# A change to a kernel

A Trainium2 kernel in raw Bass. Each change is traced through the code before it is run; then its result is given, and at the end why.

## The inputs

The reference program's inputs, by name, type and shape:

~~~text
x: float32 [8, 256, 256]
ctx_768: float32 [8, 120, 192]
L0_xattn_W_proj: float32 [192, 256]
L0_xattn_b_proj: float32 [256]
L0_xattn_g_state: float32 [256]
L0_xattn_beta_state: float32 [256]
L0_xattn_g_input: float32 [256]
L0_xattn_beta_input: float32 [256]
L0_xattn_g_out: float32 [256]
L0_xattn_beta_out: float32 [256]
L0_xattn_W_u: float32 [512, 256]
L0_xattn_b_u: float32 [256]
L0_xattn_W_r: float32 [512, 256]
L0_xattn_b_r: float32 [256]
L0_xattn_W_n: float32 [512, 256]
L0_xattn_b_n: float32 [256]
L1_xattn_ln1_g: float32 [256]
L1_xattn_ln1_b: float32 [256]
L1_xattn_a1_Wq: float32 [256, 1024]
L1_xattn_a1_Wk: float32 [256, 1024]
L1_xattn_a1_Wv: float32 [256, 1024]
L1_xattn_a1_Wo: float32 [1024, 256]
L1_xattn_a1_bo: float32 [256]
L1_xattn_ln2_g: float32 [256]
L1_xattn_ln2_b: float32 [256]
L1_xattn_a2_Wq: float32 [256, 1024]
L1_xattn_a2_Wk: float32 [192, 1024]
L1_xattn_a2_Wv: float32 [192, 1024]
L1_xattn_a2_Wo: float32 [1024, 256]
L1_xattn_a2_bo: float32 [256]
L1_xattn_ln3_g: float32 [256]
L1_xattn_ln3_b: float32 [256]
L1_xattn_ff_Wp: float32 [256, 2048]
L1_xattn_ff_bp: float32 [2048]
L1_xattn_ff_Wo: float32 [1024, 256]
L1_xattn_ff_bo: float32 [256]
~~~

## The kernel

This version passes the check below. Parts that the changes do not touch are left out, as marked.

~~~python
from collections import namedtuple
from contextlib import ExitStack
import concourse.bass as bass
from concourse import mybir
F32 = mybir.dt.float32
F32R = mybir.dt.float32r
ALU = mybir.AluOpType
ACT = mybir.ActivationFunctionType
AX = mybir.AxisListType
B, S, D = 8, 256, 256
SC, DC = 120, 192
HEADS, DH = 16, 64
PAIRS = HEADS // 2
FF = 1024
KT = D // 128
NT = S // 128
EPS = 1e-5
L0B = 2
L0T = L0B * NT
CH = 1024
STAGES = 4
VW = 3 * DH
PCOLS = ["L0_xattn_g_state", "L0_xattn_beta_state", "L0_xattn_g_input", "L0_xattn_beta_input",
         "L0_xattn_b_u", "L0_xattn_b_r", "L0_xattn_b_n", "L0_xattn_b_proj",
         "L1_xattn_ln1_g", "L1_xattn_ln1_b", "L1_xattn_ln2_g", "L1_xattn_ln2_b",
         "L1_xattn_ln3_g", "L1_xattn_ln3_b"]
NPC = KT * len(PCOLS) + 2 * FF // 128
ROWS = ["L0_xattn_b_proj", "L0_xattn_g_out", "L0_xattn_beta_out", "L1_xattn_a1_bo", "L1_xattn_a2_bo", "L1_xattn_ff_bo"]
WSETS = [["L0_xattn_W_proj", "L0_xattn_W_r", "L0_xattn_W_u", "L0_xattn_W_n"],
# ... lines 30 to 32 left out
KTILES = {"L0_xattn_W_proj": 2, "L0_xattn_W_r": 4, "L0_xattn_W_u": 4, "L0_xattn_W_n": 4,
# ... lines 34 to 36 left out
NCOL = {w: D if w.startswith("L0") or w.endswith("Wo") else 2 * FF if w.endswith("Wp") else HEADS * DH for w in KTILES}
WIDTH = {w: KTILES[w] * NCOL[w] for w in KTILES}
WCHUNKS = [-(-sum(WIDTH[w] for w in ws) // CH) for ws in WSETS]
HALF = CH // 2
AT = {"L0_xattn_W_proj": 0, "L0_xattn_W_r": 512, "L0_xattn_W_u": 1536, "L0_xattn_W_n": 2560,
# ... lines 42 to 53 left out
UNITS = [whole(0, c, c * CH) for c in range(4)] \
# ... lines 55 to 62 left out
FFN = Phase(3, 0, "L1_xattn_ln3_g", "L1_xattn_ln3_b", "L1_xattn_ff_bo", "L1_xattn_ff_Wo")
STEPS = 2 * B * PAIRS
def phase_of(b):
    return (A1, A2, FFN)[b // B]
def products_until(b, g):
    if b < B:
        return PAIRS * b + g + 1
    return PAIRS * B + 6 * (b - B) + (2, 2, 3, 3, 5, 5, 6, 6)[g]
def key_product(b, c):
    return PAIRS * B + 6 * (b - B) + (1, 4)[c]
def query_product(b, c):
    return PAIRS * B + 6 * (b - B) + (2, 3, 5, 6)[c]
def value_product(b, c):
    if b < B:
        return 4 * b + (1, 3, 2, 4)[c]
    return 4 * B + 2 * (b - B) + c + 1
def values_until(b, g):
    return value_product(b, g // 4 + (2 if b < B else 0))
def build(nc, x, ctx_p, weights, params, rows, ident_in, x1_dram, x2_dram, x3_dram, out):
    es = ExitStack()
    with es:
        def sb(name, shape, dt=F32, where=es):
            return where.enter_context(nc.sbuf_tensor(name, shape, dt))
        def sem(name):
            return es.enter_context(nc.semaphore(name))
        WH = sb("w_hi", [128, 8 * CH], F32R)
        WL = sb("w_lo", [128, 8 * CH], F32R)
# ... lines 90 to 92 left out
        ident = sb("ident", [128, 128])
# ... lines 94 to 103 left out
        ones = sb("ones", [128, S])
# ... lines 105 to 154 left out
        with ExitStack() as l1:
# ... lines 156 to 162 left out
            with ExitStack() as att:
                qkh = sb("qkT_hi", [128, PAIRS, 2, S], F32R, where=att)
                qkl = sb("qkT_lo", [128, PAIRS, 2, S], F32R, where=att)
                vh = sb("v_hi", [128, NT, PAIRS * VW], F32R, where=att)
                vl = sb("v_lo", [128, NT, PAIRS * VW], F32R, where=att)
                p = sb("p", [128, 2, 2, NT * S], where=att)
                pTh = sb("pT_hi", [128, 2, 2, NT * S], F32R, where=att)
                pTl = sb("pT_lo", [128, 2, 2, NT * S], F32R, where=att)
                negmax = sb("negmax", [128, 2, NT, 2], where=att)
                expsum = sb("expsum", [128, 2, NT, 2], where=att)
                rs = sb("rsum", [128, 2, NT * 2], where=att)
                rsw = sb("rsum_wide", [128, 2, NT, 2 * DH], where=att)
                rT = sb("rsumT", [128, S], where=att)
                of = sb("oT", [128, S], where=att)
                oh = sb("oT_hi", [128, PAIRS, S], F32R, where=att)
                ol = sb("oT_lo", [128, PAIRS, S], F32R, where=att)
                cin = sb("ctx_in", [SC, D], where=att)
# ... lines 180 to 187 left out
        bank = [es.enter_context(nc.psum_tensor(f"bank{i}", [128, 512], F32)) for i in range(8)]
# ... lines 189 to 192 left out
        zeros_ready = sem("zeros_ready")
# ... lines 194 to 203 left out
        y = {n: sem("l1_" + n) for n in (
            "in", "xb", "stats", "rstd", "xhat", "hT", "h_full", "h_hi", "h_split", "out", "stored", "c_in", "cT",
            "cT_hi", "cT_lo", "qk", "qk_hi", "qk_lo", "v", "v_hi", "v_lo", "scores", "negmax", "exp", "rsum",
            "rsum_wide", "pT", "pT_hi", "pT_lo", "o", "rT_copied", "o_norm", "o_hi", "o_lo", "wo", "up", "gelu", "glu",
            "f_hi", "f_lo", "down")}
        NI = B // L0B
        def wcols(name, kt, lo_col, n):
            a = AT[name] + kt * NCOL[name] + lo_col
            return WH[:, a:a + n], WL[:, a:a + n]
        def load_weights(sp, first, last):
            for n in range(first, last):
                if n >= STAGES:
                    sp.wait_ge(w_ready, n - STAGES + 1)
                for i, (c, col) in enumerate(UNITS[n].src):
                    sp.dma_start(stage[:, n % STAGES, i, :], weights[c][:, col:col + HALF]).then_inc(staged[n % STAGES], 16)
        def unit_of(buf, n):
            u = UNITS[n]
            part = buf[:, u.at:u.at + u.width].rearrange("p (a n) -> p a n", a=2)
            return part[:, :, u.half * HALF:(u.half + 1) * HALF]
        def weights_hi(act, n):
            act.wait_ge(staged[n % STAGES], 32 * (n // STAGES + 1))
            src, dst = stage[:, n % STAGES, :, :], unit_of(WH, n)
            if UNITS[n].scaled:
                nc.scalar.mul(dst, src, DH ** -0.5).then_inc(w_hi_ready, 1)
            else:
                nc.scalar.copy(dst, src).then_inc(w_hi_ready, 1)
        def weights_lo(dve, n):
            dve.wait_ge(staged[n % STAGES], 32 * (n // STAGES + 1))
            dve.wait_ge(w_hi_ready, n + 1)
            src, dst, hi = stage[:, n % STAGES, :, :], unit_of(WL, n), unit_of(WH, n).bitcast(F32)
            if UNITS[n].scaled:
                nc.vector.scalar_tensor_tensor(out=dst, in0=src, scalar=DH ** -0.5, in1=hi,
                                               op0=ALU.mult, op1=ALU.subtract).then_inc(w_ready, 1)
            else:
                nc.vector.tensor_tensor(dst, src, hi, ALU.subtract).then_inc(w_ready, 1)
        def v_bank(b, c):
            return bank[7 if b < B or c == 0 else 3]
        def v_rows(b):
            return 128 if b < B else SC
        def v_src(b, c):
            return v_bank(b, c)[0:v_rows(b), :].rearrange("p (g e d) -> p g e d", g=4, e=2)
        def v_dst(buf, b, c):
            half = slice(c % 2 * 4 * VW, (c % 2 + 1) * 4 * VW)
            return buf[0:v_rows(b), c // 2, half].rearrange("p (g s d) -> p g s d", g=4, s=3)[:, :, 0:3:2, :]
        def first_c():
            return bank[4][:, :].rearrange("p (k n) -> p k n", k=KT)[:, :, 0:L0B * SC]
        def first_tokT():
            return bank[4][:, :].rearrange("p (k n) -> p k n", k=KT)[:, :, 0:L0B * SC]
        def c_src():
            return bank[7][:, :].rearrange("p (k n) -> p k n", k=KT)[:, :, 0:SC]
        def k_bank(b, c):
            return bank[3 if c == 1 or b == B else 7]
        def k_src(b, c, e):
            return k_bank(b, c)[e * DH:(e + 1) * DH, 0:4 * SC].rearrange("p (g n) -> p g n", g=4)
        def k_dst(buf, c, e):
            return buf[e * DH:(e + 1) * DH, 4 * c:4 * c + 4, e * SC:(e + 1) * SC]
        def q_bank(b, c):
            return bank[7 if c == 0 and b == B else 3]
        def q_src(b, c):
            return q_bank(b, c)[:, :].rearrange("p (g n) -> p g n", g=2)
        def qk_src():
            return bank[3][:, :].rearrange("p (a n) -> p a n", a=2)
        def score_bank(G, e):
            return bank[(2 * G + e) % 3 if G < STEPS // 2 else G % 3]
# ... lines 268 to 271 left out
        def cols_of(G):
            return S if G < STEPS // 2 else SC
        def apart(engine):
            engine.sem_inc(passed, 1)
# ... lines 276 to 280 left out
            def batches(dram, first, n):
                return dram[bass.ds(first, n), :, :].rearrange("b (t p) d -> p (b t) d", p=128)
# ... lines 283 to 351 left out
        def _(pool):
# ... lines 353 to 359 left out
            def state_scale(it):
                scale_and_shift(rstdx, vx, nmrx, negmx, z["stats"], z["rstd"], it)
# ... lines 362 to 378 left out
            def out_scale(it):
                scale_and_shift(rstd, ve, nmr, negm, z["ostats"], z["orstd"], it)
            def routed_scale(it):
                scale_and_shift(rstd2, ve2, nmr2, negm2, z["rstats"], z["rrstd"], it)
# ... lines 383 to 402 left out
            def inverse_std(b):
                pool.wait_ge(y["stats"], (b + 1) * 3 * NT)
                nc.gpsimd.tensor_tensor(rstd[:, 0:NT], mv[:, 0:NT, 1], neg_half[:, 0:NT], ALU.pow
                                        ).then_inc(y["rstd"], 1)
            def add_bias(b):
                pool.wait_ge(y["in"], (b + 1) * 16)
                if b >= 2:
                    pool.wait_ge(y["out"], b - 1)
                nc.gpsimd.tensor_tensor(xb[:, b % 2, :, :], xin[:, :, :],
                                        row(phase_of(b).bias).unsqueeze(1).broadcast_to([128, NT, D]),
                                        ALU.add).then_inc(y["xb"], 1)
            def widen_sums(G):
                pool.wait_ge(y["rsum"], G + 1)
                nc.gpsimd.tensor_tensor(rsw[:, G % 2, :, :].rearrange("p t (e d) -> p (t e) d", e=2),
                                        rs[:, G % 2, :].unsqueeze(2).broadcast_to([128, NT * 2, DH]),
                                        ones[:, :].rearrange("p (n d) -> p n d", d=DH), ALU.mult
                                        ).then_inc(y["rsum_wide"], 1)
            def split_o(G):
                pool.wait_ge(y["o_norm"], G + 1)
                nc.gpsimd.tensor_tensor(oh[:, G % PAIRS, :], of[:, :], ones[:, :], ALU.mult).then_inc(y["o_hi"], 1)
                pool.wait_ge(y["o_hi"], G + 1)
                nc.gpsimd.tensor_tensor(ol[:, G % PAIRS, :], of[:, :], oh[:, G % PAIRS, :].bitcast(F32),
                                        ALU.subtract).then_inc(y["o_lo"], 1)
            def step(G):
                b, i = divmod(G, PAIRS)
                widen_sums(G)
                if i == 0:
                    inverse_std(b + 1)
                if i == 3:
                    add_bias(b + 1)
                if G >= 1:
                    split_o(G - 1)
# ... lines 435 to 445 left out
        def _(act):
# ... lines 447 to 574 left out
            def round_context(b):
                act.wait_ge(y["cT"], b - B + 1)
                nc.scalar.copy(ch[:, :, :], c_src()).then_inc(y["cT_hi"], 1)
            def softmax_pair(G):
                cols = cols_of(G)
# ... lines 580 to 587 left out
            def round_pT(G):
                r, n = (128, NT * S) if cols_of(G) == S else (SC, S)
                for e in range(2):
                    act.wait_ge(y["pT"], 2 * G + e + 1)
                    nc.scalar.copy(pTh[0:r, G % 2, e, 0:n], bank[4 + e][0:r, 0:n]).then_inc(y["pT_hi"], 1)
            def copy_rT(G):
                act.wait_ge(y["o"], G + 1)
                nc.scalar.copy(rT[:, :], bank[6][:, S:2 * S]).then_inc(y["rT_copied"], 1)
            def round_self(b, g):
                act.wait_ge(y["qk"], products_until(b, g))
                nc.scalar.copy(qkh[:, g, :, :], qk_src()).then_inc(y["qk_hi"], 1)
            def round_keys(b, c):
                act.wait_ge(y["qk"], key_product(b, c))
                for e in range(2):
                    last = nc.scalar.copy(k_dst(kdh, c, e), k_src(b, c, e))
                last.then_inc(y["qk_hi"], 1)
            def round_queries(b, c):
                act.wait_ge(y["qk"], query_product(b, c))
                nc.scalar.copy(qkh[:, 2 * c:2 * c + 2, 0, :], q_src(b, c)).then_inc(y["qk_hi"], 1)
            def round_values(b, c):
                act.wait_ge(y["v"], value_product(b, c))
                nc.scalar.copy(v_dst(vh, b, c), v_src(b, c)).then_inc(y["v_hi"], 1)
            def step_self(G):
                b, i = divmod(G, PAIRS)
                turn = b == B - 1
                if i == 4:
                    round_values(b, 1)
                if i == 5:
                    round_values(b, 3)
                if i == 6:
                    if turn:
                        round_queries(B, 0)
                    else:
                        round_values(b + 1, 0)
                if i == 7:
                    round_values(b + 1, 0 if turn else 2)
                round_pT(G)
                softmax_pair(G + 1)
                if i == 3:
                    prepare(b + 1)
                if i <= 4:
                    round_self(b, i + 3)
                elif not turn:
                    round_self(b + 1, i - 5)
                elif i == 5:
                    round_keys(B, 0)
                elif i == 6:
                    round_queries(B, 1)
                if b == 0 and i in (0, 2, 4):
                    weights_hi(act, 9 + i // 2)
                if turn and i <= 2:
                    weights_hi(act, 12 + i)
                if turn and i >= 5:
                    weights_hi(act, 10 + i)
                if G >= 1:
                    copy_rT(G - 1)
            def step_cross(G):
                b, i = divmod(G, PAIRS)
                more = b + 1 < 2 * B
                if i == 4 and more:
                    round_context(b + 1)
                if i == 5 and more:
                    round_keys(b + 1, 0)
                if i == 6 and more:
                    round_values(b + 1, 0)
                round_pT(G)
                if G + 1 < STEPS:
                    softmax_pair(G + 1)
                if i == 3:
                    prepare(b + 1)
                if i == 0:
                    round_keys(b, 1)
                if i in (1, 2):
                    round_queries(b, i + 1)
                if i == 3:
                    round_values(b, 1)
                if i in (5, 6) and more:
                    round_queries(b + 1, i - 5)
                if b == B and i in (3, 4):
                    act.wait_ge(y["wo"], B)
                    weights_hi(act, 15 + i)
                if not more and i >= 3:
                    weights_hi(act, 17 + i)
                copy_rT(G - 1)
            def feed_forward(b):
                it = b - 2 * B
                for j in range(FF // 128):
                    act.wait_ge(y["up"], it * 8 + j + 1)
                    if 8 * it + j >= 2:
                        act.wait_ge(y["glu"], it * 8 + j - 1)
                    nc.scalar.activation(gl[:, j % 2, :], bank[j % 4][:, S:2 * S], ACT.Gelu,
                                         bias=pp[:, NPC - 8 + j:NPC - 7 + j]).then_inc(y["gelu"], 1)
                    if j >= 1:
                        round_f(it, j - 1)
                    if j == 1 and it == 0:
                        copy_rT(STEPS - 1)
                        weights_hi(act, 25)
                round_f(it, FF // 128 - 1)
                if b + 1 < 3 * B:
                    prepare(b + 1)
            def round_f(it, j):
                act.wait_ge(y["glu"], it * 8 + j + 1)
                if it >= 1:
                    act.wait_ge(y["down"], 8 * (it - 1) + j + 1)
                nc.scalar.copy(fh[:, j, :], fu[:, j % 2, :]).then_inc(y["f_hi"], 1)
            act.wait_ge(z["out"], NI)
            weights_hi(act, 8)
# ... lines 695 to 709 left out
        def _(dve):
# ... lines 711 to 880 left out
            def prepare_stats(b):
                dve.wait_ge(y["in"], 16 * (b + 1))
                statistics(lambda t: xin[:, t, :], mv, NT, y["stats"], b * 3 * NT)
            def prepare_xhat(b):
                dve.wait_ge(y["rstd"], b + 1)
                normalise(lambda t: xhat[:, t, :], lambda t: xin[:, t, :], mv, rstd, NT, y["xhat"])
# ... lines 887 to 896 left out
            def context_low(b):
                dve.wait_ge(y["cT_hi"], b - B + 1)
                nc.vector.tensor_tensor(cl[:, :, :], c_src(), ch[:, :, :].bitcast(F32),
                                        ALU.subtract).then_inc(y["cT_lo"], 1)
# ... lines 901 to 917 left out
            def pT_low(G):
                r, n = (128, NT * S) if cols_of(G) == S else (SC, S)
                for e in range(2):
                    dve.wait_ge(y["pT_hi"], 2 * G + e + 1)
                    nc.vector.tensor_tensor(pTl[0:r, G % 2, e, 0:n], bank[4 + e][0:r, 0:n],
                                            pTh[0:r, G % 2, e, 0:n].bitcast(F32),
                                            ALU.subtract).then_inc(y["pT_lo"], 1)
            def normalise_o(G):
                dve.wait_ge(y["rT_copied"], G + 1)
                if G >= 1:
                    dve.wait_ge(y["o_lo"], G)
                nc.vector.tensor_tensor(of[:, :], bank[6][:, 0:S], rT[:, :], ALU.mult).then_inc(y["o_norm"], 1)
            def residual(b):
                dve.wait_ge(y["xb"], b + 1)
                dve.wait_ge(y["stored"], 16 * (b + 1))
                if b < 2 * B:
                    dve.wait_ge(y["wo"], b + 1)
                else:
                    dve.wait_ge(y["down"], 8 * (b - 2 * B + 1))
                for t in range(NT):
                    acc = bank[7][:, t * D:(t + 1) * D] if b < 2 * B else bank[7 - t][:, 0:D]
                    last = nc.vector.tensor_tensor(xo[:, t, :], acc, xb[:, b % 2, t, :], ALU.add)
                last.then_inc(y["out"], 1)
            def self_low(b, g):
                dve.wait_ge(y["qk_hi"], products_until(b, g))
                nc.vector.tensor_tensor(qkl[:, g, :, :], qk_src(), qkh[:, g, :, :].bitcast(F32),
                                        ALU.subtract).then_inc(y["qk_lo"], 1)
            def keys_low(b, c):
                dve.wait_ge(y["qk_hi"], key_product(b, c))
                for e in range(2):
                    last = nc.vector.tensor_tensor(k_dst(kdl, c, e), k_src(b, c, e), k_dst(kdh, c, e).bitcast(F32),
                                                   ALU.subtract)
                last.then_inc(y["qk_lo"], 1)
            def queries_low(b, c):
                dve.wait_ge(y["qk_hi"], query_product(b, c))
                nc.vector.tensor_tensor(qkl[:, 2 * c:2 * c + 2, 0, :], q_src(b, c),
                                        qkh[:, 2 * c:2 * c + 2, 0, :].bitcast(F32),
                                        ALU.subtract).then_inc(y["qk_lo"], 1)
            def values_low(b, c):
                dve.wait_ge(y["v_hi"], value_product(b, c))
                nc.vector.tensor_tensor(v_dst(vl, b, c), v_src(b, c), v_dst(vh, b, c).bitcast(F32),
                                        ALU.subtract).then_inc(y["v_lo"], 1)
            def step_self(G):
                b, i = divmod(G, PAIRS)
                turn = b == B - 1
                inverse_sums(G)
                row_max(G + 1)
                if i == 2 and b >= 1:
                    residual(b - 1)
                if i == 3:
                    prepare_full(b + 1, 7)
                if i == 4:
                    values_low(b, 1)
                if i == 5:
                    values_low(b, 3)
                if i == 6:
                    if turn:
                        queries_low(B, 0)
                    else:
                        values_low(b + 1, 0)
                if i == 7:
                    values_low(b + 1, 0 if turn else 2)
                pT_low(G)
                if i == 0:
                    prepare_stats(b + 1)
                if i == 1:
                    prepare_xhat(b + 1)
                if i == 3:
                    prepare_lo(b + 1)
                if i <= 4:
                    self_low(b, i + 3)
                elif not turn:
                    self_low(b + 1, i - 5)
                elif i == 5:
                    keys_low(B, 0)
                elif i == 6:
                    queries_low(B, 1)
                if b == 0 and i in (0, 2, 4):
                    weights_lo(dve, 9 + i // 2)
                if turn and i <= 2:
                    weights_lo(dve, 12 + i)
                if turn and i >= 5:
                    weights_lo(dve, 10 + i)
                if turn and i == 4:
                    zero_keys(0, G)
                if G >= 1:
                    normalise_o(G - 1)
            def step_cross(G):
                b, i = divmod(G, PAIRS)
                more = b + 1 < 2 * B
                inverse_sums(G)
                if G + 1 < STEPS:
                    row_max(G + 1)
                if i == 2:
                    residual(b - 1)
                if i == 3:
                    prepare_full(b + 1, 7)
                if i == 4 and more:
                    context_low(b + 1)
                if i == 5 and more:
                    keys_low(b + 1, 0)
                if i == 6 and more:
                    values_low(b + 1, 0)
                pT_low(G)
                if i == 0:
                    prepare_stats(b + 1)
                if i == 1:
                    prepare_xhat(b + 1)
                if i == 3:
                    prepare_lo(b + 1)
                if i == 0:
                    keys_low(b, 1)
                if i in (1, 2):
                    queries_low(b, i + 1)
                if i == 3:
                    values_low(b, 1)
                if i in (5, 6) and more:
                    queries_low(b + 1, i - 5)
                if b == B and i == 0:
                    zero_keys(1, G)
                if b == B and i in (3, 4):
                    weights_lo(dve, 15 + i)
                if not more and i >= 3:
                    weights_lo(dve, 17 + i)
                normalise_o(G - 1)
            def zero_keys(c, read):
                dve.wait_ge(y["scores"], read)
                for k_ in (kdh, kdl):
                    nc.vector.memset(k_[0:DH, 4 * c:4 * c + 4, SC:2 * SC].bitcast(F32), 0.0)
                    last = nc.vector.memset(k_[DH:128, 4 * c:4 * c + 4, 0:SC].bitcast(F32), 0.0)
                last.then_inc(zeros_ready, 1)
            def f_low(it, j):
                dve.wait_ge(y["f_hi"], it * 8 + j + 1)
                nc.vector.tensor_tensor(fl[:, j, :], fu[:, j % 2, :], fh[:, j, :].bitcast(F32),
                                        ALU.subtract).then_inc(y["f_lo"], 1)
            def feed_forward(b):
                it = b - 2 * B
                for j in range(FF // 128):
                    dve.wait_ge(y["gelu"], it * 8 + j + 1)
                    if 8 * it + j >= 2:
                        dve.wait_ge(y["f_lo"], it * 8 + j - 1)
                    nc.vector.scalar_tensor_tensor(out=fu[:, j % 2, :], in0=bank[j % 4][:, 0:S],
                                                   scalar=pp[:, NPC - 16 + j:NPC - 15 + j], in1=gl[:, j % 2, :],
                                                   op0=ALU.add, op1=ALU.mult).then_inc(y["glu"], 1)
                    if j >= 1:
                        f_low(it, j - 1)
                    if it == 0 and j == 1:
                        normalise_o(STEPS - 1)
                        weights_lo(dve, 25)
                    if it == 0 and j == 3:
                        residual(b - 1)
                    if b + 1 < 3 * B:
                        if j == 3:
                            prepare_stats(b + 1)
                        if j == 4:
                            prepare_xhat(b + 1)
                        if j == 7:
                            prepare_full(b + 1, 4)
                f_low(it, FF // 128 - 1)
                if b + 1 < 3 * B:
                    prepare_lo(b + 1)
                residual(b)
            dve.wait_ge(z["out"], NI)
            weights_lo(dve, 8)
            for v_ in (vh, vl):
                for pr in range(PAIRS):
                    last = nc.vector.memset(v_[:, :, pr * VW + DH:pr * VW + 2 * DH].bitcast(F32), 0.0)
            last.then_inc(zeros_ready, 1)
            prepare_stats(0)
            prepare_xhat(0)
            context_low(B)
# ... lines 1089 to 1103 left out
        def _(pe):
            def product(dst, terms):
                n = len(terms)
                for i, ((lh, ll), (rh, rl)) in enumerate(terms):
                    nc.tensor.matmul(dst, lh, rh, start=(i == 0), stop=False)
                    nc.tensor.matmul(dst, lh, rl, start=False, stop=False)
                    last = nc.tensor.matmul(dst, ll, rh, start=False, stop=(i == n - 1))
                return last
# ... lines 1112 to 1272 left out
            def scores(G):
                b, g = divmod(G, PAIRS)
                if 1 <= G < STEPS // 2:
                    pe.wait_ge(y["exp"], 2 * G - 1)
                if G >= STEPS // 2:
                    pe.wait_ge(y["exp"], max(STEPS, 2 * G - 4))
                pe.wait_ge(y["qk_lo"], products_until(b, g))
                if b == B and g in (0, 4):
                    pe.wait_ge(zeros_ready, 2 + g // 4)
                for t in range(NT):
                    tt = slice(t * 128, (t + 1) * 128)
                    if b < B:
                        for n, (lhs, rhs) in enumerate(((qkh, qkh), (qkh, qkl), (qkl, qkh))):
                            for e in range(2):
                                pr = slice(e * DH, (e + 1) * DH)
                                last = nc.tensor.matmul(score_bank(G, e)[:, t * S:(t + 1) * S],
                                                        lhs[pr, g, 0, tt], rhs[pr, g, 1, :],
                                                        start=(n == 0), stop=(n == 2))
                    else:
                        last = product(score_bank(G, 0)[:, t * S:t * S + 2 * SC],
                                       [((qkh[:, g, 0, tt], qkl[:, g, 0, tt]), (kdh[:, g, :], kdl[:, g, :]))])
                last.then_inc(y["scores"], 1)
            def transpose_p(G):
                cols = cols_of(G)
                for e in range(2):
                    pe.wait_ge(y["exp"], 2 * G + e + 1)
                    if G >= 1:
                        pe.wait_ge(y["pT_lo"], 2 * G + e - 1)
                    for t in range(NT):
                        for j in range(NT if cols == S else 1):
                            n = min(cols, 128)
                            last = nc.tensor.transpose(bank[4 + e][0:n, j * S + t * 128:j * S + (t + 1) * 128],
                                                       p[:, G % 2, e, t * cols + j * 128:t * cols + j * 128 + n],
                                                       ident[:, :])
                    last.then_inc(y["pT"], 1)
            def weighted_values(G):
                b, g = divmod(G, PAIRS)
                cols = cols_of(G)
                r = min(cols, 128)
                pe.wait_ge(y["rsum_wide"], G + 1)
                if G == 0:
                    pe.wait_ge(zeros_ready, 1)
                if G >= 1:
                    pe.wait_ge(y["o_norm"], G)
                for t in range(NT):
                    nc.tensor.transpose(bank[6][:, S + t * 128:S + (t + 1) * 128], rsw[:, G % 2, t, :], ident[:, :])
                terms = []
                for e in range(2):
                    for j in range(NT if cols == S else 1):
                        vc = slice(g * VW + e * DH, g * VW + e * DH + 128)
                        pc = slice(j * S, (j + 1) * S)
                        terms.append(((vh[0:r, j, vc], vl[0:r, j, vc]), (pTh[0:r, G % 2, e, pc], pTl[0:r, G % 2, e, pc])))
                pe.wait_ge(y["pT_lo"], 2 * G + 2)
                pe.wait_ge(y["v_lo"], values_until(b, g))
                product(bank[6][:, 0:S], terms).then_inc(y["o"], 1)
            def project_out(b, first, last_g):
                if first == 0:
                    if b == 2 * B - 1:
                        pe.wait_ge(y["h_full"], KT * (b + 2))
                    else:
                        pe.wait_ge(y["v_lo"], values_until(b + 1, 0))
                    if b % B == 0:
                        pe.wait_ge(w_ready, 12 if b == 0 else 20)
                for g in range(first, last_g):
                    pe.wait_ge(y["o_lo"], b * PAIRS + g + 1)
                    for t in range(NT):
                        tt = slice(t * 128, (t + 1) * 128)
                        wh, wl = wcols(phase_of(b).wo, g, 0, D)
                        dst = bank[7][:, t * D:(t + 1) * D]
                        nc.tensor.matmul(dst, oh[:, g, tt], wh, start=(g == 0 and t == 0), stop=False)
                        nc.tensor.matmul(dst, oh[:, g, tt], wl, start=False, stop=False)
                        last = nc.tensor.matmul(dst, ol[:, g, tt], wh, start=False,
                                                stop=(g == PAIRS - 1 and t == NT - 1))
                if last_g == PAIRS:
                    last.then_inc(y["wo"], 1)
            def hidden(b):
                return [(hh[:, b % 2, kt, :], hl[:, b % 2, kt, :]) for kt in range(KT)]
            def project_self(b, g):
                pe.wait_ge(y["h_split"], b + 1)
                if PAIRS * b + g >= 1:
                    pe.wait_ge(y["qk_lo"], PAIRS * b + g)
                if b == 0 and g == 0:
                    pe.wait_ge(w_ready, 8)
                h = hidden(b)
                for i, w in enumerate((A1W + "q", A1W + "k")):
                    last = product(bank[3][:, i * S:(i + 1) * S],
                                   [(wcols(w, kt, g * 128, 128), h[kt]) for kt in range(KT)])
                last.then_inc(y["qk"], 1)
            def project_values(b, c):
                if value_product(b, c) >= 2:
                    pe.wait_ge(y["v_lo"], value_product(b, c) - 1)
                if b < B:
                    pe.wait_ge(y["h_full"], KT * ((b + 2) if c in (1, 3) else (b + 1)))
                    pe.wait_ge(y["h_split"], b + 1)
                    if b == 0 and c < 2:
                        pe.wait_ge(w_ready, 9 + c)
                    tt = slice(c // 2 * 128, (c // 2 + 1) * 128)
                    left = [(hh[:, b % 2, kt, tt], hl[:, b % 2, kt, tt]) for kt in range(KT)]
                else:
                    pe.wait_ge(y["cT_lo"], b - B + 1)
                    pe.wait_ge(y["qk_lo"], (query_product(b, 0) if b == B else key_product(b, 0)) if c == 0
                               else query_product(b, 3))
                    if b == B:
                        pe.wait_ge(w_ready, (13, 18)[c])
                    left = [(ch[:, kt, :], cl[:, kt, :]) for kt in range(KT)]
                name = (A1W if b < B else A2W) + "v"
                product(v_bank(b, c)[0:v_rows(b), :],
                        [(left[kt], wcols(name, kt, c % 2 * 512, 512)) for kt in range(KT)]).then_inc(y["v"], 1)
            def project_keys(b, c):
                pe.wait_ge(y["cT_lo"], b - B + 1)
                if c == 1 or b == B:
                    pe.wait_ge(y["qk_lo"], key_product(b, c) - 1)
                if b == B:
                    pe.wait_ge(w_ready, (14, 16)[c])
                for g in range(4):
                    last = product(k_bank(b, c)[:, g * SC:(g + 1) * SC],
                                   [(wcols(A2W + "k", kt, (4 * c + g) * 128, 128), (ch[:, kt, :], cl[:, kt, :]))
                                    for kt in range(KT)])
                last.then_inc(y["qk"], 1)
            def project_queries(b, c):
                pe.wait_ge(y["h_split"], b + 1)
                if c == 0:
                    pe.wait_ge(y["v_lo"], values_until(b - 1, 7))
                else:
                    pe.wait_ge(y["qk_lo"], query_product(b, c) - 1)
                if b == B and c in (0, 2):
                    pe.wait_ge(w_ready, (15, 0, 17)[c])
# ... lines 1400 to 1404 left out
            def step_self(G):
                b, i = divmod(G, PAIRS)
                turn = b == B - 1
                scores(G + 1)
                transpose_p(G)
                if i <= 4:
                    project_self(b, i + 3)
                elif not turn:
                    project_self(b + 1, i - 5)
                elif i == 5:
                    project_keys(B, 0)
                elif i == 6:
                    project_queries(B, 1)
                if G >= 1:
                    weighted_values(G - 1)
                if i == 0 and b >= 1:
                    project_out(b - 1, 3, 6)
                if i == 1 and b >= 1:
                    project_out(b - 1, 6, 8)
                if i == 2:
                    if b == 0:
                        pe.wait_ge(y["v_lo"], value_product(0, 2))
                    else:
                        pe.wait_ge(y["out"], b)
                    prepare(b + 1, 7)
                if i in (3, 4):
                    project_values(b, 1 if i == 3 else 3)
                if i == 5:
                    if turn:
                        project_queries(B, 0)
                    else:
                        project_values(b + 1, 0)
                if i == 6:
                    project_values(b + 1, 0 if turn else 2)
                if i == 7:
                    project_out(b, 0, 3)
            def step_cross(G):
                b, i = divmod(G, PAIRS)
                more = b + 1 < 2 * B
                if G + 1 < STEPS:
                    scores(G + 1)
                transpose_p(G)
                if i == 0:
                    project_keys(b, 1)
                if i in (1, 2):
                    project_queries(b, i + 1)
                if i == 3:
                    project_values(b, 1)
                if i in (5, 6) and more:
                    project_queries(b + 1, i - 5)
                weighted_values(G - 1)
                if i == 0:
                    project_out(b - 1, 3 if b == B else 5, 6)
                if i == 1:
                    project_out(b - 1, 6, 8)
                if i == 2:
                    pe.wait_ge(y["out"], b)
                    prepare(b + 1, 7)
                if i == 3 and more:
                    pe.wait_ge(y["h_full"], KT * (b + 2))
                    context(b + 1)
                if i == 4 and more:
                    project_keys(b + 1, 0)
                if i == 5 and more:
                    project_values(b + 1, 0)
                if i == 6:
                    project_out(b, 0, 2)
                if i == 7:
                    project_out(b, 2, 5)
            def feed_forward(b):
                it = b - 2 * B
                pe.wait_ge(y["h_split"], b + 1)
                if it == 0:
                    pe.wait_ge(w_ready, 24)
                for j in range(FF // 128):
                    if 8 * it + j >= 4:
                        pe.wait_ge(y["glu"], it * 8 + j - 3)
                    for i in range(2):
                        last = product(bank[j % 4][:, i * S:(i + 1) * S],
                                       [(wcols("L1_xattn_ff_Wp", kt, i * FF + j * 128, 128), hidden(b)[kt])
                                        for kt in range(KT)])
                    last.then_inc(y["up"], 1)
                    if it == 0 and j == 1:
                        weighted_values(STEPS - 1)
                    if j == 3:
                        if it == 0:
                            project_out(b - 1, 5, 8)
                            pe.wait_ge(w_ready, 26)
                        pe.wait_ge(y["out"], b)
                    if j >= 4:
                        down(it, j - 4)
                    if j == 6 and b + 1 < 3 * B:
                        prepare(b + 1, 4)
                for j in range(4, FF // 128):
                    down(it, j)
# ... lines 1500 to 1525 left out
def kernel(**inputs):
# ... lines 1527 to 1558 left out
    aps = [nc.dram_tensor(n, v.shape, _mybir.dt.float32, kind="ExternalInput").ap() for n, v in arrays.items()]
    mid = [nc.dram_tensor(f"x{i}_dram", (B, S, D), _mybir.dt.float32, kind="Internal").ap() for i in (1, 2, 3)]
    out = nc.dram_tensor("out_0_dram", (B, S, D), _mybir.dt.float32, kind="ExternalOutput").ap()
# ... lines 1562 to 1564 left out
~~~

## The check

Each version is built for the chip and then run in the instruction-level simulator with its race detector on. The run must end, and the outputs must be finite and agree with the reference within bounds. A version can fail by a data race, a semaphore race, a deadlock, NaN or inf, wrong values, a read of memory that it has not written, or a refusal by the build. The simulator fills memory that was never written with NaN and refuses most reads of bytes that still belong to an earlier tile.

## Change 1, to the kernel above

~~~diff
--- before.py
+++ after.py
@@ -19,7 +19,7 @@
 L0T = L0B * NT
 CH = 1024
 STAGES = 4
-VW = 3 * DH
+VW = 2 * DH
 PCOLS = ["L0_xattn_g_state", "L0_xattn_beta_state", "L0_xattn_g_input", "L0_xattn_beta_input",
          "L0_xattn_b_u", "L0_xattn_b_r", "L0_xattn_b_n", "L0_xattn_b_proj",
          "L1_xattn_ln1_g", "L1_xattn_ln1_b", "L1_xattn_ln2_g", "L1_xattn_ln2_b",
@@ -163,8 +163,7 @@
             with ExitStack() as att:
                 qkh = sb("qkT_hi", [128, PAIRS, 2, S], F32R, where=att)
                 qkl = sb("qkT_lo", [128, PAIRS, 2, S], F32R, where=att)
-                vh = sb("v_hi", [128, NT, PAIRS * VW], F32R, where=att)
-                vl = sb("v_lo", [128, NT, PAIRS * VW], F32R, where=att)
+                vv = sb("v_hi_lo", [128, NT, HEADS * VW], F32R, where=att)
                 p = sb("p", [128, 2, 2, NT * S], where=att)
                 pTh = sb("pT_hi", [128, 2, 2, NT * S], F32R, where=att)
                 pTl = sb("pT_lo", [128, 2, 2, NT * S], F32R, where=att)
@@ -172,8 +171,10 @@
                 expsum = sb("expsum", [128, 2, NT, 2], where=att)
                 rs = sb("rsum", [128, 2, NT * 2], where=att)
                 rsw = sb("rsum_wide", [128, 2, NT, 2 * DH], where=att)
-                rT = sb("rsumT", [128, S], where=att)
-                of = sb("oT", [128, S], where=att)
+                rT = sb("rsumT", [128, 2, S], where=att)
+                ob = sb("oT_low_values", [128, S], where=att)
+                of = sb("oT", [128, 2, S], where=att)
+                on = sb("oT_scaled", [128, S], where=att)
                 oh = sb("oT_hi", [128, PAIRS, S], F32R, where=att)
                 ol = sb("oT_lo", [128, PAIRS, S], F32R, where=att)
                 cin = sb("ctx_in", [SC, D], where=att)
@@ -204,7 +205,7 @@
         y = {n: sem("l1_" + n) for n in (
             "in", "xb", "stats", "rstd", "xhat", "hT", "h_full", "h_hi", "h_split", "out", "stored", "c_in", "cT",
             "cT_hi", "cT_lo", "qk", "qk_hi", "qk_lo", "v", "v_hi", "v_lo", "scores", "negmax", "exp", "rsum",
-            "rsum_wide", "pT", "pT_hi", "pT_lo", "o", "rT_copied", "o_norm", "o_hi", "o_lo", "wo", "up", "gelu", "glu",
+            "rsum_wide", "rT", "pT", "pT_hi", "pT_lo", "o", "rT_copied", "o_low", "o_sum", "o_norm", "o_hi", "o_lo", "wo", "up", "gelu", "glu",
             "f_hi", "f_lo", "down")}
         NI = B // L0B
         def wcols(name, kt, lo_col, n):
@@ -242,9 +243,10 @@
             return 128 if b < B else SC
         def v_src(b, c):
             return v_bank(b, c)[0:v_rows(b), :].rearrange("p (g e d) -> p g e d", g=4, e=2)
-        def v_dst(buf, b, c):
-            half = slice(c % 2 * 4 * VW, (c % 2 + 1) * 4 * VW)
-            return buf[0:v_rows(b), c // 2, half].rearrange("p (g s d) -> p g s d", g=4, s=3)[:, :, 0:3:2, :]
+        def v_dst(b, c, low):
+            part = vv[0:v_rows(b), c // 2, c % 2 * 4 * 2 * VW:(c % 2 + 1) * 4 * 2 * VW]
+            part = part.rearrange("p (g s d) -> p g s d", g=4, s=4)
+            return part[:, :, 1:3, :] if low else part[:, :, 0:4:3, :]
         def first_c():
             return bank[4][:, :].rearrange("p (k n) -> p k n", k=KT)[:, :, 0:L0B * SC]
         def first_tokT():
@@ -418,10 +420,15 @@
                                         ones[:, :].rearrange("p (n d) -> p n d", d=DH), ALU.mult
                                         ).then_inc(y["rsum_wide"], 1)
             def split_o(G):
+                pool.wait_ge(y["o_sum"], G + 1)
+                pool.wait_ge(y["rT_copied"], G + 1)
+                if G >= 1:
+                    pool.wait_ge(y["o_lo"], G)
+                nc.gpsimd.tensor_tensor(on[:, :], of[:, G % 2, :], rT[:, G % 2, :], ALU.mult).then_inc(y["o_norm"], 1)
                 pool.wait_ge(y["o_norm"], G + 1)
-                nc.gpsimd.tensor_tensor(oh[:, G % PAIRS, :], of[:, :], ones[:, :], ALU.mult).then_inc(y["o_hi"], 1)
+                nc.gpsimd.tensor_tensor(oh[:, G % PAIRS, :], on[:, :], ones[:, :], ALU.mult).then_inc(y["o_hi"], 1)
                 pool.wait_ge(y["o_hi"], G + 1)
-                nc.gpsimd.tensor_tensor(ol[:, G % PAIRS, :], of[:, :], oh[:, G % PAIRS, :].bitcast(F32),
+                nc.gpsimd.tensor_tensor(ol[:, G % PAIRS, :], on[:, :], oh[:, G % PAIRS, :].bitcast(F32),
                                         ALU.subtract).then_inc(y["o_lo"], 1)
             def step(G):
                 b, i = divmod(G, PAIRS)
@@ -591,8 +598,14 @@
                     act.wait_ge(y["pT"], 2 * G + e + 1)
                     nc.scalar.copy(pTh[0:r, G % 2, e, 0:n], bank[4 + e][0:r, 0:n]).then_inc(y["pT_hi"], 1)
             def copy_rT(G):
+                act.wait_ge(y["rT"], G + 1)
+                if G >= 2:
+                    act.wait_ge(y["o_norm"], G - 1)
+                nc.scalar.copy(rT[:, G % 2, :], bank[3][:, 0:S]).then_inc(y["rT_copied"], 1)
+            def copy_low_values(G):
                 act.wait_ge(y["o"], G + 1)
-                nc.scalar.copy(rT[:, :], bank[6][:, S:2 * S]).then_inc(y["rT_copied"], 1)
+                nc.scalar.copy(ob[0:DH, :], bank[6][DH:128, 0:S])
+                nc.scalar.copy(ob[DH:128, :], bank[6][0:DH, S:2 * S]).then_inc(y["o_low"], 1)
             def round_self(b, g):
                 act.wait_ge(y["qk"], products_until(b, g))
                 nc.scalar.copy(qkh[:, g, :, :], qk_src()).then_inc(y["qk_hi"], 1)
@@ -606,10 +619,12 @@
                 nc.scalar.copy(qkh[:, 2 * c:2 * c + 2, 0, :], q_src(b, c)).then_inc(y["qk_hi"], 1)
             def round_values(b, c):
                 act.wait_ge(y["v"], value_product(b, c))
-                nc.scalar.copy(v_dst(vh, b, c), v_src(b, c)).then_inc(y["v_hi"], 1)
+                nc.scalar.copy(v_dst(b, c, False), v_src(b, c)).then_inc(y["v_hi"], 1)
             def step_self(G):
                 b, i = divmod(G, PAIRS)
                 turn = b == B - 1
+                if G >= 1:
+                    copy_rT(G - 1)
                 if i == 4:
                     round_values(b, 1)
                 if i == 5:
@@ -640,10 +655,11 @@
                 if turn and i >= 5:
                     weights_hi(act, 10 + i)
                 if G >= 1:
-                    copy_rT(G - 1)
+                    copy_low_values(G - 1)
             def step_cross(G):
                 b, i = divmod(G, PAIRS)
                 more = b + 1 < 2 * B
+                copy_rT(G - 1)
                 if i == 4 and more:
                     round_context(b + 1)
                 if i == 5 and more:
@@ -668,9 +684,11 @@
                     weights_hi(act, 15 + i)
                 if not more and i >= 3:
                     weights_hi(act, 17 + i)
-                copy_rT(G - 1)
+                copy_low_values(G - 1)
             def feed_forward(b):
                 it = b - 2 * B
+                if it == 0:
+                    copy_rT(STEPS - 1)
                 for j in range(FF // 128):
                     act.wait_ge(y["up"], it * 8 + j + 1)
                     if 8 * it + j >= 2:
@@ -680,7 +698,7 @@
                     if j >= 1:
                         round_f(it, j - 1)
                     if j == 1 and it == 0:
-                        copy_rT(STEPS - 1)
+                        copy_low_values(STEPS - 1)
                         weights_hi(act, 25)
                 round_f(it, FF // 128 - 1)
                 if b + 1 < 3 * B:
@@ -922,11 +940,13 @@
                     nc.vector.tensor_tensor(pTl[0:r, G % 2, e, 0:n], bank[4 + e][0:r, 0:n],
                                             pTh[0:r, G % 2, e, 0:n].bitcast(F32),
                                             ALU.subtract).then_inc(y["pT_lo"], 1)
-            def normalise_o(G):
-                dve.wait_ge(y["rT_copied"], G + 1)
-                if G >= 1:
-                    dve.wait_ge(y["o_lo"], G)
-                nc.vector.tensor_tensor(of[:, :], bank[6][:, 0:S], rT[:, :], ALU.mult).then_inc(y["o_norm"], 1)
+            def add_low_values(G):
+                dve.wait_ge(y["o_low"], G + 1)
+                if G >= 2:
+                    dve.wait_ge(y["o_norm"], G - 1)
+                nc.vector.tensor_tensor(of[0:DH, G % 2, :], bank[6][0:DH, 0:S], ob[0:DH, :], ALU.add)
+                nc.vector.tensor_tensor(of[DH:128, G % 2, :], bank[6][DH:128, S:2 * S], ob[DH:128, :], ALU.add
+                                        ).then_inc(y["o_sum"], 1)
             def residual(b):
                 dve.wait_ge(y["xb"], b + 1)
                 dve.wait_ge(y["stored"], 16 * (b + 1))
@@ -955,7 +975,7 @@
                                         ALU.subtract).then_inc(y["qk_lo"], 1)
             def values_low(b, c):
                 dve.wait_ge(y["v_hi"], value_product(b, c))
-                nc.vector.tensor_tensor(v_dst(vl, b, c), v_src(b, c), v_dst(vh, b, c).bitcast(F32),
+                nc.vector.tensor_tensor(v_dst(b, c, True), v_src(b, c), v_dst(b, c, False).bitcast(F32),
                                         ALU.subtract).then_inc(y["v_lo"], 1)
             def step_self(G):
                 b, i = divmod(G, PAIRS)
@@ -1001,7 +1021,7 @@
                 if turn and i == 4:
                     zero_keys(0, G)
                 if G >= 1:
-                    normalise_o(G - 1)
+                    add_low_values(G - 1)
             def step_cross(G):
                 b, i = divmod(G, PAIRS)
                 more = b + 1 < 2 * B
@@ -1039,7 +1059,7 @@
                     weights_lo(dve, 15 + i)
                 if not more and i >= 3:
                     weights_lo(dve, 17 + i)
-                normalise_o(G - 1)
+                add_low_values(G - 1)
             def zero_keys(c, read):
                 dve.wait_ge(y["scores"], read)
                 for k_ in (kdh, kdl):
@@ -1062,7 +1082,7 @@
                     if j >= 1:
                         f_low(it, j - 1)
                     if it == 0 and j == 1:
-                        normalise_o(STEPS - 1)
+                        add_low_values(STEPS - 1)
                         weights_lo(dve, 25)
                     if it == 0 and j == 3:
                         residual(b - 1)
@@ -1079,10 +1099,6 @@
                 residual(b)
             dve.wait_ge(z["out"], NI)
             weights_lo(dve, 8)
-            for v_ in (vh, vl):
-                for pr in range(PAIRS):
-                    last = nc.vector.memset(v_[:, :, pr * VW + DH:pr * VW + 2 * DH].bitcast(F32), 0.0)
-            last.then_inc(zeros_ready, 1)
             prepare_stats(0)
             prepare_xhat(0)
             context_low(B)
@@ -1278,7 +1294,7 @@
                     pe.wait_ge(y["exp"], max(STEPS, 2 * G - 4))
                 pe.wait_ge(y["qk_lo"], products_until(b, g))
                 if b == B and g in (0, 4):
-                    pe.wait_ge(zeros_ready, 2 + g // 4)
+                    pe.wait_ge(zeros_ready, 1 + g // 4)
                 for t in range(NT):
                     tt = slice(t * 128, (t + 1) * 128)
                     if b < B:
@@ -1305,26 +1321,27 @@
                                                        p[:, G % 2, e, t * cols + j * 128:t * cols + j * 128 + n],
                                                        ident[:, :])
                     last.then_inc(y["pT"], 1)
+            def transpose_sums(G):
+                pe.wait_ge(y["rsum_wide"], G + 1)
+                for t in range(NT):
+                    last = nc.tensor.transpose(bank[3][:, t * 128:(t + 1) * 128], rsw[:, G % 2, t, :], ident[:, :])
+                last.then_inc(y["rT"], 1)
             def weighted_values(G):
                 b, g = divmod(G, PAIRS)
                 cols = cols_of(G)
-                r = min(cols, 128)
-                pe.wait_ge(y["rsum_wide"], G + 1)
-                if G == 0:
-                    pe.wait_ge(zeros_ready, 1)
+                r, tiles = min(cols, 128), NT if cols == S else 1
                 if G >= 1:
-                    pe.wait_ge(y["o_norm"], G)
-                for t in range(NT):
-                    nc.tensor.transpose(bank[6][:, S + t * 128:S + (t + 1) * 128], rsw[:, G % 2, t, :], ident[:, :])
-                terms = []
-                for e in range(2):
-                    for j in range(NT if cols == S else 1):
-                        vc = slice(g * VW + e * DH, g * VW + e * DH + 128)
-                        pc = slice(j * S, (j + 1) * S)
-                        terms.append(((vh[0:r, j, vc], vl[0:r, j, vc]), (pTh[0:r, G % 2, e, pc], pTl[0:r, G % 2, e, pc])))
+                    pe.wait_ge(y["o_sum"], G)
                 pe.wait_ge(y["pT_lo"], 2 * G + 2)
                 pe.wait_ge(y["v_lo"], values_until(b, g))
-                product(bank[6][:, 0:S], terms).then_inc(y["o"], 1)
+                for e in range(2):
+                    dst = bank[6][:, e * S:(e + 1) * S]
+                    for j in range(tiles):
+                        vs = vv[0:r, j, (2 * g + e) * VW:(2 * g + e + 1) * VW]
+                        pc = slice(j * S, (j + 1) * S)
+                        nc.tensor.matmul(dst, vs, pTh[0:r, G % 2, e, pc], start=(j == 0), stop=False)
+                        last = nc.tensor.matmul(dst, vs, pTl[0:r, G % 2, e, pc], start=False, stop=(j == tiles - 1))
+                last.then_inc(y["o"], 1)
             def project_out(b, first, last_g):
                 if first == 0:
                     if b == 2 * B - 1:
@@ -1407,6 +1424,8 @@
                 turn = b == B - 1
                 scores(G + 1)
                 transpose_p(G)
+                if G >= 1:
+                    pe.wait_ge(y["rT_copied"], G)
                 if i <= 4:
                     project_self(b, i + 3)
                 elif not turn:
@@ -1438,12 +1457,20 @@
                     project_values(b + 1, 0 if turn else 2)
                 if i == 7:
                     project_out(b, 0, 3)
+                if i <= 4:
+                    pe.wait_ge(y["qk_lo"], products_until(b, i + 3))
+                elif not turn:
+                    pe.wait_ge(y["qk_lo"], products_until(b + 1, i - 5))
+                elif i <= 6:
+                    pe.wait_ge(y["qk_lo"], key_product(B, 0) if i == 5 else query_product(B, 1))
+                transpose_sums(G)
             def step_cross(G):
                 b, i = divmod(G, PAIRS)
                 more = b + 1 < 2 * B
                 if G + 1 < STEPS:
                     scores(G + 1)
                 transpose_p(G)
+                pe.wait_ge(y["rT_copied"], G)
                 if i == 0:
                     project_keys(b, 1)
                 if i in (1, 2):
@@ -1471,6 +1498,15 @@
                     project_out(b, 0, 2)
                 if i == 7:
                     project_out(b, 2, 5)
+                if i == 0:
+                    pe.wait_ge(y["qk_lo"], key_product(b, 1))
+                if i in (1, 2):
+                    pe.wait_ge(y["qk_lo"], query_product(b, i + 1))
+                if i == 3:
+                    pe.wait_ge(y["v_lo"], value_product(b, 1))
+                if i in (5, 6) and more:
+                    pe.wait_ge(y["qk_lo"], query_product(b + 1, i - 5))
+                transpose_sums(G)
             def feed_forward(b):
                 it = b - 2 * B
                 pe.wait_ge(y["h_split"], b + 1)
~~~

### Trace

1. The hunks, in order.
- `VW` goes from 192 to 128.
- `vh`, `vl` become one `vv` [128, 2, 2048]. `rT` and `of` get two slots; `ob` and `on` are new.
- New semaphores `rT`, `o_low`, `o_sum`.
- `v_dst(b, c, low)` picks slots of a four-slot pair.
- Pool `split_o` now does the scaling into `on`.
- ACT `copy_rT` reads bank 3 and moves to the start of each step; `copy_low_values` reads bank 6. In `feed_forward`, `copy_rT(STEPS - 1)` moves to the top.
- DVE `normalise_o` becomes `add_low_values`; the zero memsets and their `zeros_ready` increment go, and the wait in `scores` drops by one.
- PE gains `transpose_sums` into bank 3; `weighted_values` fills both halves of bank 6. `step_self` and `step_cross` gain a wait on `rT_copied` and waits on the bank 3 product.
- PE `feed_forward` appears only as context.

2. Space. The old `vh` and `vl` took 2 x 12288 = 24576 bytes per partition; `vv` takes 2 x 2048 x 4 = 16384. The additions are four times 1024. The net change is minus 4096 bytes.

3. Value layout. A pair spans 256 columns, as slots of 64: high values of e=0 and e=1 go to slots 0 and 3 (`0:4:3`), low values to 1 and 2. The stationary operand for head 2g is [hi, lo] and for head 2g+1 is [lo, hi]. So bank 6 columns 0:256 hold high on rows 0:64 and low on 64:128, and columns 256:512 the reverse. `ob[0:DH]` takes rows 64:128 of the first half, `ob[DH:128]` rows 0:64 of the second, and the two adds pair each with its high part on matching partitions. The sum is (hi+lo)(ph+pl). Every column of a head is written by `round_values` or `values_low`, so no zero filler is needed; cross batches use rows 0:120 on both sides.

4. Does `start=(j == 0)` for e=1 damage e=0? By the Trainium skill's PSUM page, the first matmul clears bits over the bank, not data. The e=0 group is complete by then, so its values stay.

5. `zeros_ready`. The printed increments left are `zero_keys(0, G)` and `zero_keys(1, G)`: values 1 and 2. The waits are `1 + g // 4`, 1 at g=0 and 2 at g=4. These agree, and the wait in `weighted_values(0)` left with its memset.

6. Are the double buffers guarded? `copy_rT(G)` waits `o_norm` >= G-1, which `split_o(G-2)` sets when it has read the same slot. `add_low_values(G)` has the same wait for `of`. `on` is rewritten only after `o_lo` >= G. For `ob`, ACT waits `o` >= G+1, and PE issues that product after `o_sum` >= G, so the previous add has read `ob`. Bank 6 has the same guard. DVE reads bank 6 after `o_low`, hence after both ACT copies on that in-order queue. All closed by those waits.

7. New operands. ACT and DVE touch PSUM, with one PSUM input per DVE instruction. Pool reads only `of`, `rT`, `on`, `oh` and `ones` in SBUF, so the ban on GpSimd in PSUM holds.

8. Bank 3 in `step_self`. At G=0 PE ends with `qk_lo` >= products_until(0, 3) = 4, then `transpose_sums(0)` writes columns 0:256. At G=1 it waits `rT_copied` >= 1 before `project_self(0, 4)`. At a middle trip, b=3, i=6 (G=30), the product is `project_self(4, 1)` and the end wait is 8*4+2 = 34, its own count. On the turn (b=7), i=5 waits key 65 and i=6 waits query 67, both products in bank 3; at i=7 nothing new is in bank 3. `project_queries(B, 0)` and `project_values(B, 0)` use bank 7.

9. Bank 3 in `step_cross`. At i=0 `project_keys(b, 1)`, at i=1,2 queries, at i=3 `project_values(b, 1)`, and at i=5,6 the queries of b+1 use it; each has its matching end wait. At i=4 and i=7 there is no product in bank 3.

10. Can the end waits close a cycle? At step G PE waits for DVE's `self_low` of that step. DVE needs `pT_low(G)`, which needs `round_pT(G)` and `transpose_p(G)`, issued earlier by PE. ACT's `copy_rT(G-1)` needs `transpose_sums(G-1)`, at the end of PE's previous step, and `o_norm` >= G-2, from Pool's step G-2. Pool's `split_o(G-1)` needs `copy_low_values(G-1)`, which needs `weighted_values(G-1)`, placed before PE's end wait. At i=3, `prepare_lo` needs ACT's `prepare`, and that needs `prepare_full`, fed by PE at i=2. Nothing points forward, as far as the printed lines show.

11. The last trip. G=127 ends with `transpose_sums(127)` into bank 3, columns 0:256. ACT reads them as the first instruction of `feed_forward(2B)`: `copy_rT(STEPS - 1)`, `nc.scalar.copy(rT[:, G % 2, :], bank[3][:, 0:S])`. In every other step PE waits `rT_copied` before bank 3 is reused. Who waits for `rT_copied` to reach 128 here?

12. PE `feed_forward` with it=0 writes `bank[j % 4][:, i * S:(i + 1) * S]`, so j=3 writes bank 3, both halves. Its waits before that product:
- `h_split` >= 17 comes from the preparation at i=3 of b=15.
- `w_ready` >= 24 is unit 23, `weights_lo(dve, 17 + i)` at i=6.
- `if 8 * it + j >= 4` is false for j = 0 to 3, so no `glu` wait.
- `weighted_values(127)` at j=1 waits `o_sum` >= 127, `pT_lo` >= 256 and `v_lo`. `o_sum` 127 follows `copy_low_values(126)`, ACT's last instruction of step 127, which precedes `copy_rT(127)`. `pT_lo` 256 follows `round_pT(127)`, earlier still.
None follows the copy.

13. Could a later wait cover it? `project_out(b - 1, 5, 8)` waits `o_lo` up to 128, which does follow `rT_copied` >= 128 through `split_o(127)`. But it sits in `if j == 3:`, after the bank 3 product has been issued. The `glu` wait starts at j=4. Both come too late. Before the change bank 3's last cross use was `project_values(15, 1)`, covered by the `v_lo` wait, so no such wait was needed.

14. Consequence. ACT's read of bank 3 and PE's matmul into the same columns have no order between them. In time the copy probably lands before j=3, since three groups of products come first, so values may well be right; the engines are independent, however, and the PSUM page makes two engines on one bank a collision to be guarded by semaphore. A detector that asks for an ordering sees none.

15. Weighing. Layout, counts, slots and steady-state bank 3 traffic hold. The one fault is the last trip's hand-over of bank 3 to the feed-forward: the missing order exists on every schedule, with no deadlock found before it. The forecast is a reported data race between `copy_rT(127)` and the j=3 product.

Verdict before the run: it fails with a data race (chance of passing: 6 in 100).

### Result

The version failed with a data race.

~~~text
PsumBankConflict: PSUM bank conflict (core 0): PE WRITE(bank3) and the earlier Activation READ(bank3) both use PSUM bank 3, partitions 0-31, and nothing orders them: the earlier instruction is Activation instruction #1533 and engine PE is only synchronized with Activation instructions through #1532.
Prior Instruction I-4531 : ACT TensorCopy wait:S[l1_o_norm]>=126 out=[dt.float32@rsumT_set+256:[[512, 128], [1, 256]]] in=[dt.float32@bank3_set:[[512, 128], [1, 256]]]  update:S[l1_rT_copied]++1
Current Instruction I-16707 :  PE Matmult out=[dt.float32@bank3_set:[[512, 128], [1, 256]]] in=[dt.float32r@hT_hi_set:[[1024, 128], [1, 256]], dt.float32r@w_hi_set+4480:[[8192, 128], [1, 128]]] start_tensor_calc=True stop_tensor_calc=False tile_size=(128, 128) tile_position=(0, 0) 
~~~

## Trying a fix

Steps 11 to 14 found this fault. Activation #1533, the read behind `o_norm` >= 126, is `copy_rT(127)`; PE, synchronized only through #1532, writes bank 3 at j=3. PE must wait for `rT_copied` >= `STEPS`; the it=0 entry supplies that before every feed-forward product.

~~~diff
--- before.py
+++ after.py
@@ -1513,4 +1513,5 @@
                 if it == 0:
                     pe.wait_ge(w_ready, 24)
+                    pe.wait_ge(y["rT_copied"], STEPS)
                 for j in range(FF // 128):
                     if 8 * it + j >= 4:
~~~

The 128th increment comes with the last copy, so PE writes bank 3 only after that read. No cycle opens: the copy needs `transpose_sums(127)`, already issued by PE, and `o_norm` >= 126 from `split_o(125)`, while ACT's earlier work needs only products of step 127 or before. No space is added. The remaining risk is a later fault in the left-out epilogue or in the feed-forward's memory that this race hid; a pass is likely. Chance of passing: 88 in 100.

The patched version passed the check.

The run confirms that one wait on `rT_copied` orders the last copy before the bank 3 product, with no deadlock; the patched version was not run on a chip. The patch cures the fault and keeps the whole change, but orders more than needed: the products of j=0 to 2 in banks 0 to 2 wait too. By the printed code, a wait directly before the j=3 product would do. The try's claim that no cycle opens took the order of the calls from step 127 into `feed_forward` for granted, since the lines that make those calls are left out; the pass settles it for the simulator.

## Why change 1 failed

The deciding rule is in the Trainium skill's PSUM page: two engines on one bank and quadrant must be ordered, so a read must be finished before another engine writes there. Before the change ACT read `rT` from bank 6, and `weighted_values` waited on `v_lo` after bank 3's last use. A chip has the same gap: an overlap raises `PSUM_COLLISION` and can spoil the read. Whether they would overlap in time is not run.

The trace in hindsight. Steps 11 to 13 decided the case and hold: they asked who waits for `rT_copied` to reach 128, went through the waits before j=3 and showed that the `o_lo` wait comes after the product. The pass of the patched version settles for the simulator the value layout of step 3, the two-slot guards of step 6 and the doubt about a cycle in step 10. Steps 5 and 10 rested on printed lines alone, since parts of the engines' code are left out.

To carry over. When a transposed or partial result moves to another PSUM bank, follow its last trip into the next phase: check that the first product there into that bank is ordered after the last read, by a wait on the reader's semaphore or on one raised after that read, placed before the product is issued and not further down the same iteration.
